# A change to a kernel

A Trainium2 kernel in Tile for eight cores. Each change is traced through the code before it is run; then its result is given, and at the end why.

## The inputs

From the reference program:

~~~python
kernel_name = 'mk_decoder_postln_d1_seqx_r8_51a411'
~~~

The reference program's inputs, by name, type and shape, before any split over the cores:

~~~text
x: bfloat16 [4, 256, 256]
ctx_512: bfloat16 [4, 256, 64]
L0_attn_Wq: bfloat16 [256, 256]
L0_attn_Wk: bfloat16 [256, 64]
L0_attn_Wv: bfloat16 [256, 64]
L0_attn_Wo: bfloat16 [256, 256]
L0_xattn_W0: bfloat16 [8, 64, 32]
L0_xattn_a_self0: bfloat16 [8, 32]
L0_xattn_a_neigh0: bfloat16 [8, 32]
L0_xattn_b0: bfloat16 [8, 32]
L0_xattn_W1: bfloat16 [8, 256, 32]
L0_xattn_a_self1: bfloat16 [8, 32]
L0_xattn_a_neigh1: bfloat16 [8, 32]
L0_xattn_b1: bfloat16 [8, 32]
L0_ffn_gate_w: bfloat16 [256, 8]
L0_ffn_gate_b: bfloat16 [8]
L0_ffn_w1: bfloat16 [8, 256, 1024]
L0_ffn_b1: bfloat16 [8, 1024]
L0_ffn_w2: bfloat16 [8, 1024, 256]
L0_ffn_b2: bfloat16 [8, 256]
~~~

## The kernel

This version passes the check below. Parts that the changes do not touch are left out, as marked.

~~~python
import numpy as np
import concourse.bass as bass
from concourse import mybir
from concourse.kernels.custom_comms.operand import DstId, remote_transfer
from concourse.libnrt import PhysicalAddress, get_dma_mask_from_physical, logical_to_physical_core_id
BF = mybir.dt.bfloat16
F32 = mybir.dt.float32
F32R = mybir.dt.float32r
U32 = mybir.dt.uint32
I32 = mybir.dt.int32
ACT = mybir.ActivationFunctionType
ALU = mybir.AluOpType
AX = mybir.AxisListType
ENG = mybir.EngineType
G8 = [list(range(8))]
ISQ = float(1.0 / np.sqrt(np.float32(8.0)))
def input_shard_spec():
    return {
        "x": (("core_a", "core_b"), None, None),
        "ctx_512": (("core_a", "core_b"), None, None),
    }
def _tables():
# ... lines 23 to 32 left out
    heads = ((row // 8)[:, None] == (row // 8)[None, :]).astype(np.float32)
    grp = ((row[:, None] // 4) == np.arange(8)[None, :]).astype(np.float32)
    rep = ((row[:, None] % 4) == np.arange(4)[None, :]).astype(np.float32)
    hmask = np.concatenate([((row // 32)[:, None] + 4 * kb == np.arange(8)[None, :]) for kb in range(2)], 1).astype(np.float32)
    misc = np.concatenate([maskj, iota, heads, grp, rep, hmask], 1)
    causal, bias = [], []
    for r in range(2):
        causal.append((row[:, None] <= (2 * np.arange(64) + r)[None, :]).astype(np.float32))
        bias.append(np.where(np.arange(256)[None, :] <= (2 * row + r)[:, None], 0.0, -1.0e30).astype(np.float32))
    sel = np.zeros((16, 8, 128), np.float32)
    for h in range(8):
        sel[8 + h, h] = 1.0
    c = np.ascontiguousarray
    return c(rope), c(misc), c(np.stack(causal)), c(np.stack(bias)), sel.reshape(16, 1024)
def _route(arm, rank, sender=None):
    def phys_of(r):
        return logical_to_physical_core_id(arm.logical - arm.logical % 8 + r, arm.node_id_4, trn_type="TRN2")
    phys = phys_of(rank)
    mask = get_dma_mask_from_physical(arm.pa.phys if sender is None else phys_of(sender), phys)
    pa = PhysicalAddress.from_phys(phys)
    return DstId(rid=pa.rid, pnc=pa.pnc), [e for e in range(16) if mask >> e & 1]
def _mask(engines):
    return sum(1 << e for e in engines)
def kernel(tc, ins, outs):
    nc = tc.nc
# ... lines 58 to 64 left out
    with (
        tc.tile_pool(name="sb", bufs=1) as sb,
        tc.tile_pool(name="wk", bufs=3) as wk,
        tc.tile_pool(name="ps_sc", bufs=4, space=bass.MemoryType.PSUM) as ps_sc,
        tc.tile_pool(name="ps_mm", bufs=2, space=bass.MemoryType.PSUM) as ps_mm,
        tc.tile_pool(name="ps_pv", bufs=2, space=bass.MemoryType.PSUM) as ps_pv,
        tc.manual_schedule(),
    ):
        def sct(name):
            return ps_sc.tile([128, 512], F32, name=name, tag="sc")
        def mmt(name):
            return ps_mm.tile([128, 512], F32, name=name, tag="mm")
        def pvt(name):
            return ps_pv.tile([128, 512], F32, name=name, tag="pv")
        wz = sb.tile([128, 512], BF, name="wz")
        nc.vector.memset(wz[:], 0.0)
        identf = sb.tile([128, 128], F32, name="identf")
        nc.gpsimd.memset(identf[:], 0.0)
        nc.gpsimd.affine_select(out=identf[:], in_=identf[:], compare_op=ALU.not_equal, fill=1.0, base=0, pattern=[[-1, 128]], channel_multiplier=1)
        ident = sb.tile([128, 128], BF, name="ident")
        nc.gpsimd.tensor_copy(ident[:], identf[:])
        def busy(dst, n, w=512):
            for _ in range(n):
                nc.tensor.matmul(dst[:, 0:w], lhsT=wz[:, 0:128], rhs=wz[:, 0:w], start=True, stop=True)
        busy(pvt("warm"), 7)
        x_sb = sb.tile([128, 2, 256], BF, name="x_sb")
        nc.sync.dma_start(out=x_sb[:], in_=ins["x"][0].rearrange("(t p) d -> p t d", p=128))
        wkk = sb.tile([128, 2, 64], BF, name="wkk")
        nc.scalar.dma_start(out=wkk[:], in_=ins["L0_attn_Wk"].rearrange("(k p) n -> p k n", p=128))
        wq = sb.tile([128, 2, 256], BF, name="wq")
        nc.scalar.dma_start(out=wq[:], in_=ins["L0_attn_Wq"].rearrange("(k p) n -> p k n", p=128))
        rope = sb.tile([128, 2, 256], F32, name="rope")
        nc.sync.dma_start(out=rope[:], in_=rope_t[:, :].rearrange("p (s n) -> p s n", s=2))
        misc = sb.tile([128, misc_np.shape[1]], F32, name="misc")
        nc.scalar.dma_start(out=misc[:], in_=misc_t[:, :])
        maskj = misc[:, 0:4]
        iota8 = misc[:, 4:12]
        heads = misc[:, 12:140]
        grp8 = misc[0:32, 140:148]
        rep4 = misc[0:32, 148:152]
        hmask = misc[:, 152:168].rearrange("p (b h) -> p b h", b=2)
        wv = sb.tile([128, 2, 64], BF, name="wv")
        nc.scalar.dma_start(out=wv[:], in_=ins["L0_attn_Wv"].rearrange("(k p) n -> p k n", p=128))
        pe_par = nc.tensor.snap(nc.tensor.partition_id() % 2)
        dve_par = nc.vector.snap(nc.vector.partition_id() % 2)
        sp_par = nc.sync.snap(nc.sync.partition_id() % 2)
        pool_par = nc.gpsimd.snap(nc.gpsimd.partition_id() % 2)
        pool_opar = nc.gpsimd.snap(1 - pool_par)
        cmask = sb.tile([128, 64], F32, name="cmask")
        nc.sync.dma_start(out=cmask[:], in_=causal_t[bass.ds(sp_par, 1), :, :].rearrange("a p f -> (a p) f"))
        ctx = sb.tile([128, 2, 64], BF, name="ctx")
        nc.sync.dma_start(out=ctx[:], in_=ins["ctx_512"][0].rearrange("(i two) d -> i two d", two=2))
        w0 = sb.tile([64, 8, 32], BF, name="w0")
        nc.sync.dma_start(out=w0[:], in_=ins["L0_xattn_W0"].rearrange("h f o -> f h o"))
        def bload(key, rows, n, eng=nc.sync):
            t = sb.tile([rows, n], BF, name="bc_" + key)
            ap = ins[key][:]
            if len(ins[key].shape) == 2:
                ap = ap.rearrange("h o -> (h o)")
            eng.dma_start(out=t[:], in_=ap.rearrange("(a n) -> a n", a=1).broadcast_to([rows, n]))
            return t
        arow = sb.tile([8, 128], BF, name="arow")
        for i, key in enumerate(("a_self0", "a_neigh0", "a_self1", "a_neigh1")):
            nc.sync.dma_start(out=arow[2 * i:2 * i + 2, :], in_=ins["L0_xattn_" + key].rearrange("(b h) o -> b (h o)", b=2))
        b0r = bload("L0_xattn_b0", 1, 256, nc.gpsimd)
        selr = sb.tile([128, 8, 128], F32R, name="selr")
        nc.vector.memset(selr[:].bitcast(F32), 0.0)
        t0 = sb.tile([128, 384], F32R, name="t0")
        t1o = sb.tile([128, 128], F32R, name="t1o")
        t1n = sb.tile([128, 128], F32R, name="t1n")
        for t in (t0, t1o, t1n):
            nc.vector.memset(t[:].bitcast(F32), 0.0)
        nc.gpsimd.dma_start(out=selr[0:16].bitcast(F32), in_=sel_t[:, :].rearrange("k (h n) -> k h n", h=8))
        fw1 = sb.tile([128, 8, 2, 1024], BF, name="fw1")
        fw2 = sb.tile([128, 8, 8, 256], BF, name="fw2")
        def wload(e):
            nc.sync.dma_start(out=fw1[:, e], in_=ins["L0_ffn_w1"][e].rearrange("(k p) f -> p k f", p=128))
            nc.sync.dma_start(out=fw2[:, e], in_=ins["L0_ffn_w2"][e].rearrange("(b p) d -> p b d", p=128))
        wload(0)
        wo = sb.tile([64, 4, 256], BF, name="wo")
# ... lines 145 to 147 left out
        xq = sb.tile([128, 256], BF, name="xq")
        nc.sync.dma_start(out=xq[:], in_=ins["x"][0].rearrange("(i two) d -> i two d", two=2)[:, bass.ds(sp_par, 1), :])
        w1g = sb.tile([128, 2, 8, 32], BF, name="w1g")
        for k in range(2):
            nc.sync.dma_start(out=w1g[:, k], in_=ins["L0_xattn_W1"][:, 128 * k:128 * k + 128, :].rearrange("h f o -> f h o"))
        cbias = sb.tile([128, 256], F32, name="cbias")
        nc.sync.dma_start(out=cbias[:], in_=bias_t[bass.ds(sp_par, 1), :, :].rearrange("a p f -> (a p) f"))
        b1r = bload("L0_xattn_b1", 1, 256)
        for e in range(1, 5):
            wload(e)
        gb = bload("L0_ffn_gate_b", 128, 8)
        gw = sb.tile([128, 2, 8], BF, name="gw")
        nc.sync.dma_start(out=gw[:], in_=ins["L0_ffn_gate_w"].rearrange("(k p) e -> p k e", p=128))
        fb1 = sb.tile([64, 128], BF, name="fb1")
        nc.sync.dma_start(out=fb1[:], in_=ins["L0_ffn_b1"].rearrange("e (b p) -> (e b) p", p=128))
        fb2 = sb.tile([8, 256], BF, name="fb2")
        nc.sync.dma_start(out=fb2[:], in_=ins["L0_ffn_b2"][:, :])
        nc.scalar.preload_act_table_set("natural_log_exp_and_others")
        vpad = sb.tile([128, 2, 8 * 144], F32R, name="vpad", tag="vpad")
# ... lines 167 to 169 left out
        eps_t = sb.tile([128, 1], F32, name="eps_t")
        nc.gpsimd.memset(eps_t[:], 1e-5)
        lnbig = sb.tile([128, 1], F32, name="lnbig")
        nc.gpsimd.memset(lnbig[:], float(np.log(1e10)))
        ones_r = sb.tile([1, 128], BF, name="ones_r")
        nc.gpsimd.memset(ones_r[:], 1.0)
        ones_c = sb.tile([128, 1], F32, name="ones_c")
        nc.gpsimd.memset(ones_c[:], 1.0)
        identr = sb.tile([128, 128], F32R, name="identr")
        nc.gpsimd.tensor_copy(identr[:], identf[:])
        wkr = sb.tile([128, 2, 2, 256], BF, name="wkr")
        wk_src = wkk[:].rearrange("p k (g d) -> p (k g) d", g=8)[:, :, None, :].broadcast_to([128, 16, 4, 8])
        wk_src2 = wkk[:].rearrange("p k (g n two) -> p (k g) n two", g=8, two=2)
        nc.vector.tensor_copy(wkr[:, 0].rearrange("p k (g r d) -> p (k g) r d", g=8, r=4), wk_src)
        wk_dst = wkr[:, 1].rearrange("p k (g r n two) -> p (k g) r n two", g=8, r=4, two=2)
        for i in range(2):
            nc.vector.tensor_copy(wk_dst[:, :, :, :, i], wk_src2[:, :, None, :, 1 - i].broadcast_to([128, 16, 4, 4]))
        wqs = sb.tile([128, 2, 256], BF, name="wqs")
        wq_p = wq[:].rearrange("p k (n two) -> p (k n) two", two=2)
        wqs_p = wqs[:].rearrange("p k (n two) -> p (k n) two", two=2)
        for i in range(2):
            nc.scalar.copy(wqs_p[:, :, i], wq_p[:, :, 1 - i])
        xT = sb.tile([128, 2, 256], BF, name="xT")
        for k in range(2):
            tp = ps_mm.tile([128, 256], BF, name="tp", tag="mm")
            for t in range(2):
                nc.tensor.transpose(tp[:, 128 * t:128 * t + 128], x_sb[:, t, 128 * k:128 * k + 128], ident[:])
            nc.vector.tensor_copy(xT[:, k, :], tp[:])
        xTo = xT[:].rearrange("p k (i two) -> p k two i", two=2)
        rope_own = rope[:].rearrange("p s (i two) -> p s two i", two=2)
        kT = sb.tile([128, 2, 256], F32R, name="kT")
        qr = sb.tile([128, 2, 128], F32, name="qr")
        qbd = sb.tile([128, 2, 4, 128], F32R, name="qbd", tag="qbd")
        kps, qps = [], []
        def proj(b):
            kp = mmt("kp") if b == 0 else pvt("kp")
            qp = mmt("qp") if b == 0 else pvt("qp")
            kps.append(kp)
            qps.append(qp)
            for i in range(2):
                for k in range(2):
                    nc.tensor.matmul(kp[:, 256 * i:256 * i + 256], lhsT=wkr[:, i, k, 128 * b:128 * b + 128], rhs=xT[:, k, :], start=(k == 0), stop=(k == 1))
            for i, w in ((0, wq), (1, wqs)):
                for k in range(2):
                    nc.tensor.matmul(qp[:, 128 * i:128 * i + 128], lhsT=w[:, k, 128 * b:128 * b + 128], rhs=xTo[:, k, bass.ds(pe_par, 1), :], start=(k == 0), stop=(k == 1))
        def rotate(b):
            kt = wk.tile([128, 2, 256], F32, name="kt", bufs=2)
            nc.vector.tensor_tensor(kt[:].rearrange("p s n -> p (s n)"), kps[b][:], rope[:].rearrange("p s n -> p (s n)"), op=ALU.mult)
            nc.gpsimd.tensor_tensor(kT[:, b, :], kt[:, 0, :], kt[:, 1, :], op=ALU.add)
            qt = wk.tile([128, 2, 128], F32, name="qt", bufs=2)
            nc.vector.tensor_tensor(qt[:].rearrange("p s (a n) -> p s a n", a=1), qps[b][:, 0:256].rearrange("p (s a n) -> p s a n", s=2, a=1), rope_own[:, :, bass.ds(dve_par, 1), :], op=ALU.mult)
            nc.vector.tensor_tensor(qr[:, b], qt[:, 0, :], qt[:, 1, :], op=ALU.add)
            for j in range(4):
                if j < 2 or (b == 1 and j < 3):
                    nc.vector.tensor_scalar(qbd[:, b, j, :], qr[:, b], maskj[:, j:j + 1], None, op0=ALU.mult)
                elif b == 0:
                    nc.scalar.activation(qbd[:, b, j, :], qr[:, b], ACT.Copy, scale=maskj[:, j:j + 1])
                else:
                    nc.gpsimd.tensor_scalar(qbd[:, b, j, :], qr[:, b], maskj[:, j:j + 1], None, op0=ALU.mult)
        proj(0)
        proj(1)
        vp = qps[1]
        for t in range(2):
            for k in range(2):
                nc.tensor.matmul(vp[:, 256 + 64 * t:320 + 64 * t], lhsT=xT[:, k, 128 * t:128 * t + 128], rhs=wv[:, k, :], start=(k == 0), stop=(k == 1))
        rotate(0)
        cm4 = cmask[:, None, :].broadcast_to([128, 4, 64])
        def qk(b, t, gi):
            sc = sct("sc")
            rows = slice(32 * gi, 32 * gi + 32)
            if t == 0:
                nc.tensor.matmul(sc[:], lhsT=kT[rows, b, 0:128], rhs=qbd[rows, b].rearrange("p j q -> p (j q)"), start=True, stop=True, tile_position=(32 * gi, 0))
            else:
                nc.tensor.matmul(sc[:, 0:256].rearrange("p (j q) -> p j q", j=4), lhsT=kT[rows, b, 128:256], rhs=qbd[rows, b, :, 64:128], start=True, stop=True, tile_position=(32 * gi, 0))
            return sc
        def expo(t, sc):
            w = 128 if t == 0 else 64
            pt = wk.tile([128, 4, w], F32R, name=f"pt{t}", tag=f"pt{t}", bufs=6)
            nc.scalar.activation(pt[:], sc[:, 0:4 * w].rearrange("p (j q) -> p j q", j=4), ACT.Exp, scale=ISQ)
            return pt
        def mask(pt, eng=nc.vector):
            eng.tensor_tensor(pt[:, :, 0:64], pt[:, :, 0:64].bitcast(F32), cm4, op=ALU.mult)
        def pv_acc(b, t, gi, pt):
            g = 4 * b + gi
            lhs = vpad[:, t, 136 * g:136 * g + 128]
            lo = pvs[0][:, 0:256].rearrange("p (j q) -> p j q", j=4)
            hi = pvs[1][:, 0:256].rearrange("p (j q) -> p j q", j=4)
            if t == 0:
                nc.tensor.matmul(lo, lhsT=lhs, rhs=pt[:, :, 0:64], start=(g == 0), stop=(g == 7))
                nc.tensor.matmul(hi, lhsT=lhs, rhs=pt[:, :, 64:128], start=(g == 0), stop=False)
            else:
                nc.tensor.matmul(hi, lhsT=lhs, rhs=pt[:], start=False, stop=(g == 7))
        oT = sb.tile([64, 4, 128], F32R, name="oT")
        def normalise(half):
            src = pvs[half]
            lns = wk.tile([64, 256], F32, name="lns", tag="pt1", bufs=6)
            nc.scalar.activation(lns[:], src[64:128, 0:256], ACT.Ln)
            rs = wk.tile([64, 256], F32, name="rs", tag="pt1", bufs=6)
            nc.scalar.activation(rs[:], lns[:], ACT.Exp, scale=-1.0)
            yield
            nc.vector.tensor_tensor(oT[:, :, 64 * half:64 * half + 64], src[0:64, 0:256].rearrange("p (j q) -> p j q", j=4), rs[:].rearrange("p (j q) -> p j q", j=4), op=ALU.mult)
        tiles = [(b, t, gi) for b, t in ((0, 0), (1, 0), (0, 1), (1, 1)) for gi in range(4)]
        busy(mmt("busy"), 4)
        scs = [qk(*tiles[i]) for i in range(4)]
        pts = [expo(0, sc) for sc in scs]
        prep = ps_mm.tile([128, 392], BF, name="prep", tag="mm")
        for r in range(2):
            nc.tensor.transpose(prep[0:64, 136 + 128 * r:264 + 128 * r], ctx[:, r, :], ident[:])
        for b in range(2):
            nc.tensor.transpose(prep[:, 64 * b:64 * b + 64], w0[:].rearrange("p h o -> p (h o)")[:, 128 * b:128 * b + 128], ident[0:64, 0:64])
        nc.tensor.transpose(prep[:, 128:136], arow[:], ident[0:8, 0:8])
        busy(mmt("busy"), 5)
        rotate(1)
        for t in range(2):
            nc.vector.tensor_copy(vdiag[:, t, :, 0:8], vp[:, 256 + 64 * t:320 + 64 * t].rearrange("p (g d) -> p g d", g=8))
        pvs = [pvt("pva"), pvt("pvb")]
        wor = sb.tile([64, 4, 256], F32R, name="wor")
        for i in range(4):
            mask(pts[i], nc.gpsimd if i == 3 else nc.vector)
        w0T = sb.tile([128, 128], BF, name="w0T")
        av = sb.tile([128, 2, 2, 2, 8], BF, name="av")
        wsn0 = sb.tile([64, 16], F32R, name="wsn0")
        cT = sb.tile([64, 2, 128], BF, name="cT")
        cTr = sb.tile([64, 2, 128], F32R, name="cTr")
        kmx = sb.tile([128, 2], F32, name="kmx")
        qmx = sb.tile([128, 2], F32, name="qmx")
        okf = sb.tile([128, 2], F32, name="okf")
        oki = sb.tile([1, 1], I32, name="oki")
        def bound(stage):
            if stage == 0:
                nc.vector.tensor_reduce(qmx[:], qr[:], axis=AX.X, op=ALU.max, apply_absolute_value=True)
                nc.vector.tensor_reduce(kmx[:], kT[:].bitcast(F32), axis=AX.X, op=ALU.max, apply_absolute_value=True)
                nc.vector.tensor_tensor(qmx[:], qmx[:], kmx[:], op=ALU.mult)
            elif stage == 1:
                bdp = mmt("bdp")
                nc.tensor.matmul(bdp[:, 0:2], lhsT=heads, rhs=qmx[:], start=True, stop=True)
                nc.vector.tensor_scalar(okf[:], bdp[:, 0:2], float(np.float32(60.0 / ISQ)), None, op0=ALU.is_le)
            else:
                okp = mmt("okp")
                nc.tensor.matmul(okp[0:1, 0:2], lhsT=ones_c[:], rhs=okf[:], start=True, stop=True)
                nc.vector.tensor_reduce(oki[:], okp[0:1, 0:2], axis=AX.X, op=ALU.min)
        def spread_s(bank, b, s):
            nc.tensor.matmul(bank[:].rearrange("p (h n) -> p h n", h=2), lhsT=s, rhs=identr[:, 2 * b:2 * b + 2, None].broadcast_to([128, 2, 256]), start=True, stop=False, skip_group_check=True)
        def spread_t(bank, b, t, c0, w):
            for i in range(2):
                nc.tensor.matmul(bank[:, 256 * i + c0:256 * i + c0 + w], lhsT=selr[:, 2 * b + i, :], rhs=t, start=False, stop=False, skip_group_check=True)
        def bend(A, bank, b, c0, c1, eng):
            src = bank[:].rearrange("p (h n) -> p h n", h=2)[:, :, c0:c1]
            if eng is nc.scalar:
                nc.scalar.activation(A[:, 2 * b:2 * b + 2, c0:c1], src, ACT.Relu, scale=-0.8)
            else:
                nc.vector.tensor_scalar(A[:, 2 * b:2 * b + 2, c0:c1], src, 0.0, -0.8, op0=ALU.min, op1=ALU.mult)
        def addback(A, bank, b, c0, c1):
            dst = bank[:].rearrange("p (h n) -> p h n", h=2)[:, :, c0:c1]
            nc.tensor.matmul(dst, lhsT=identr[:], rhs=A[:, 2 * b:2 * b + 2, c0:c1], start=False, stop=False, skip_group_check=True)
        A0 = sb.tile([128, 8, 256], F32R, name="A0", tag="A")
        feat0 = sb.tile([128, 2, 8, 66], BF, name="feat0")
        nc.gpsimd.memset(feat0[:, :, :, 32:33], 1.0)
        nc.gpsimd.memset(feat0[:, :, :, 65:66], 0.0)
        fs0 = sb.tile([128, 2, 8, 32], F32, name="fs0")
        for i in range(4, 22, 2):
            pair = (i, i + 1)
            if i < 16:
                scs = [qk(*tiles[k]) for k in pair]
                pts += [expo(tiles[i][1], sc) for sc in scs]
            if i == 8:
                fp = mmt("fp")
                for r in range(2):
                    nc.tensor.matmul(fp[:, 256 * r:256 * r + 256], lhsT=cT[:, r, :], rhs=w0[:].rearrange("p h o -> p (h o)"), start=True, stop=False)
                    nc.tensor.matmul(fp[:, 256 * r:256 * r + 256], lhsT=ones_r[:], rhs=b0r[:], start=False, stop=True)
            if i == 10:
                wsp = mmt("wsp")
                for b in range(2):
                    nc.tensor.matmul(wsp[0:64, 0:16].rearrange("p (s h) -> p s h", s=2), lhsT=w0T[:, 64 * b:64 * b + 64], rhs=av[:, 0, :, b, :], start=(b == 0), stop=(b == 1))
                nc.vector.tensor_copy(wsn0[:], wsp[0:64, 0:16])
            if i == 12:
                bound(1)
            if i == 14:
                stp = mmt("stp")
                nc.tensor.matmul(stp[0:16, 0:256], lhsT=wsn0[:], rhs=cTr[:].rearrange("p r n -> p (r n)"), start=True, stop=True)
                nc.tensor.matmul(stp[0:16, 256:384].rearrange("p (a n) -> p a n", a=1), lhsT=wsn0[:], rhs=cTr[:, bass.ds(pe_par, 1), :], start=True, stop=True)
            if i == 16:
                w1Tp = ps_sc.tile([128, 2, 256], BF, name="w1Tp", tag="sc")
                for b in range(2):
                    for k in range(2):
                        nc.tensor.transpose(w1Tp[:, b, 128 * k:128 * k + 128], w1g[:, k].rearrange("p h o -> p (h o)")[:, 128 * b:128 * b + 128], ident[:])
                bound(2)
            if i >= 6:
                for k in pair:
                    pv_acc(*tiles[k - 6], pts[k - 6])
            if i < 16:
                for k in pair:
                    mask(pts[k], nc.gpsimd if k in (5, 7, 9, 11, 13) else nc.vector)
            if i == 4:
                nc.vector.tensor_copy(cT[:].rearrange("p r n -> p (r n)"), prep[0:64, 136:392])
                nc.gpsimd.tensor_copy(cTr[:], cT[:])
                nc.vector.tensor_copy(w0T[:], prep[:, 0:128])
                for l in range(2):
                    nc.vector.tensor_tensor(av[:, l], prep[:, 128 + 4 * l:132 + 4 * l].rearrange("p (s b) -> p s b", s=2)[:, :, :, None].broadcast_to([128, 2, 2, 8]), hmask[:, None].broadcast_to([128, 2, 2, 8]), op=ALU.mult)
            if i == 6:
                bound(0)
            if i == 14:
                nc.vector.tensor_copy(t0[0:16], stp[0:16, 0:384])
                nc.gpsimd.tensor_copy(wor[:], wo[:])
                nc.scalar.copy(fs0[:].rearrange("p r h o -> p (r h o)"), fp[:])
            if i == 16:
                okv = nc.values_load(oki[0:1, 0:1], engines=[ENG.PE, ENG.Activation, ENG.DVE], min_val=0, max_val=128)
                norm0, norm1 = normalise(0), normalise(1)
                next(norm0)
                next(norm0, None)
        next(norm1)
        banks0 = {}
        w1T = sb.tile([128, 2, 256], BF, name="w1T")
        def spread0(b):
            banks0[b] = sct("tb")
            spread_s(banks0[b], b, t0[:, 256:384])
            spread_t(banks0[b], b, t0[:, 0:256], 0, 256)
        spread0(0)
        spread0(1)
        bend(A0, banks0[0], 0, 0, 256, nc.vector)
        bend(A0, banks0[1], 1, 0, 256, nc.scalar)
        next(norm1, None)
        nc.scalar.copy(w1T[:], w1Tp[:])
        w1r = sb.tile([128, 2, 272], F32R, name="w1r")
        nc.gpsimd.tensor_copy(w1r[:, :, 0:256], w1g[:].rearrange("p k h o -> p k (h o)"))
        wide = tc.alloc_semaphore("wide")
        with tc.If(okv < 128):
            fs = [wk.tile([128, 2, 256], F32, name="fs", tag="pt0", bufs=6) for _ in range(2)]
            ft = fs[0][:].rearrange("p a n -> p (a n)").rearrange("p (j q) -> p j q", j=4)
            sel32 = [wk.tile([32, 4, 128], F32R, name="sel32", tag="pt0", bufs=6) for _ in range(2)]
            mx = sb.tile([128, 32], F32, name="mx")
            mbd = wk.tile([32, 4, 128], F32R, name="mbd", tag="pt0", bufs=6)
            fe = wk.tile([128, 4, 128], F32R, name="fe", tag="pt0", bufs=6)
            fl = wk.tile([64, 256], F32, name="fl", tag="pt1", bufs=6)
            fp0, fp1 = mmt("fp0"), mmt("fp1")
            finished = {}
            with tc.tile_critical(name="wide", done=finished):
                count = [0]
                def step(eng, ops):
                    if count[0]:
                        eng.wait_ge(wide, count[0])
                    for what, a, kw in ops:
                        last = getattr(eng, what)(*a, **kw)
                    last.then_inc(wide, 1)
                    count[0] += 1
                def op(what, *a, **kw):
                    return (what, a, kw)
                V, S, T = nc.vector, nc.scalar, nc.tensor
                step(V, [op("tensor_copy", sel32[c][:], grp8[:, 4 * c:4 * c + 4, None].broadcast_to([32, 4, 128])) for c in range(2)])
                for g in range(8):
                    rows = slice(32 * (g % 4), 32 * (g % 4) + 32)
                    step(T, [
                        op("matmul", (fp0, fp1)[j // 2][:, 256 * (j % 2):256 * (j % 2) + 256], lhsT=qbd[rows, g // 4, j, :], rhs=kT[rows, g // 4, :], start=(j % 2 == 0), stop=True, tile_position=(32 * (g % 4), 0), skip_group_check=True)
                        for j in range(4)
                    ])
                    for c, fp in enumerate((fp0, fp1)):
                        step(V, [op("tensor_tensor", fs[c][:], fp[:].rearrange("p (j n) -> p j n", j=2), cbias[:, None, :].broadcast_to([128, 2, 256]), op=ALU.add)])
                    step(V, [op("tensor_reduce", mx[:, 4 * g + 2 * c:4 * g + 2 * c + 2], fs[c][:], axis=AX.X, op=ALU.max) for c in range(2)])
                step(T, [op("transpose", fp0[0:32, 0:128], mx[:], identf[:])])
                step(V, [op("scalar_tensor_tensor", mbd[:], fp0[0:32, None, 0:128].broadcast_to([32, 4, 128]), -1.0, rep4[:, :, None].broadcast_to([32, 4, 128]), op0=ALU.mult, op1=ALU.mult)])
                for t in range(2):
                    q0, w = 64 * t, 128 - 64 * t
                    for g in range(8):
                        b, rows = g // 4, slice(32 * (g % 4), 32 * (g % 4) + 32)
                        sc = fp1[:, 0:4 * w].rearrange("p (j q) -> p j q", j=4)
                        step(T, [op("matmul", sc, lhsT=sel32[g // 4][:, g % 4, :], rhs=mbd[:, :, q0:128], start=True, stop=False)])
                        step(T, [op("matmul", sc, lhsT=kT[rows, b, 128 * t:128 * t + 128], rhs=qbd[rows, b, :, q0:128], start=False, stop=True, tile_position=(32 * (g % 4), 0))])
                        step(V, [op("tensor_scalar", ft[:, :, 0:w], sc, 0.0, None, op0=ALU.min)])
                        step(S, [op("activation", fe[:, :, 0:w], ft[:, :, 0:w], ACT.Exp, scale=ISQ)])
                        step(V, [op("tensor_tensor", fe[:, :, 0:64], fe[:, :, 0:64].bitcast(F32), cm4, op=ALU.mult)])
                        lhs = vpad[:, t, 136 * g:136 * g + 128]
                        hi = pvs[1][:, 0:256].rearrange("p (j q) -> p j q", j=4)
                        if t == 0:
                            step(T, [
                                op("matmul", pvs[0][:, 0:256].rearrange("p (j q) -> p j q", j=4), lhsT=lhs, rhs=fe[:, :, 0:64], start=(g == 0), stop=(g == 7)),
                                op("matmul", hi, lhsT=lhs, rhs=fe[:, :, 64:128], start=(g == 0), stop=False),
                            ])
                        else:
                            step(T, [op("matmul", hi, lhsT=lhs, rhs=fe[:, :, 0:64], start=False, stop=(g == 7))])
                for half in range(2):
                    step(S, [op("activation", fl[:], pvs[half][64:128, 0:256], ACT.Ln)])
                    step(S, [op("activation", fl[:], fl[:], ACT.Exp, scale=-1.0)])
                    step(V, [op("tensor_tensor", oT[:, :, 64 * half:64 * half + 64], pvs[half][0:64, 0:256].rearrange("p (j q) -> p j q", j=4), fl[:].rearrange("p (j q) -> p j q", j=4), op=ALU.mult)])
                finished[(wide, count[0])] = [*fs, *sel32, mx, mbd, fe, fl, fp0, fp1, pvs[0], pvs[1], oT]
        yp = mmt("yp")
        nc.tensor.matmul(yp[:, 0:256], lhsT=ident[:], rhs=xq[:], start=True, stop=False)
        for j in range(4):
            nc.tensor.matmul(yp[:, 0:256], lhsT=oT[:, j, :], rhs=wor[:, j, :], start=False, stop=(j == 3))
        for b in (2, 3):
            spread0(b)
        bend(A0, banks0[2], 2, 0, 256, nc.scalar)
        for r in range(2):
            nc.gpsimd.tensor_copy(feat0[:, r, :, 0:32], fs0[:, r])
            nc.gpsimd.tensor_tensor(feat0[:, r, :, 33:65], fs0[:, r], feat0[:, r, :, 0:32], op=ALU.subtract)
        def ln_stats(src, nm, st=None):
            if st is None:
                st = sb.tile([128, 6], F32, name="st" + nm)
                nc.vector.bn_stats(st[:], src)
            mv = sb.tile([128, 2], F32, name="mv" + nm)
            nc.vector.bn_aggr(mv[:], st[:])
            lv = sb.tile([128, 1], F32, name="lv" + nm)
            nc.scalar.activation(lv[:], mv[:, 1:2], ACT.Ln, bias=eps_t[:])
            rstd = sb.tile([128, 1], F32, name="rstd" + nm)
            nc.scalar.activation(rstd[:], lv[:], ACT.Exp, scale=-0.5)
            return mv, rstd
        def layernorm(dst, src, nm, st=None):
            mv, rstd = ln_stats(src, nm, st)
            nc.vector.tensor_scalar(dst, src, mv[:, 0:1], rstd[:], op0=ALU.subtract, op1=ALU.mult)
        x1d = sb.tile([128, 256], F32, name="x1d")
        x1 = sb.tile([128, 256], F32, name="x1")
        st1 = sb.tile([128, 6], F32, name="st1")
        nc.vector.bn_stats(st1[:], yp[:, 0:256])
        mv1 = sb.tile([128, 2], F32, name="mv1")
        nc.vector.bn_aggr(mv1[:], st1[:])
        nc.vector.tensor_scalar(x1d[:], yp[:, 0:256], mv1[:, 0:1], None, op0=ALU.subtract)
        lv1, std1, big1, rstd1 = [sb.tile([128, 1], F32, name=n) for n in ("lv1", "std1", "big1", "rstd1")]
# ... lines 486 to 492 left out
        mk0 = sb.tile([128, 2, 128], F32, name="mk0")
        nc.vector.tensor_scalar(mk0[:], x1v, std1[:], big1[:], op0=ALU.subtract, op1=ALU.mult)
        nc.scalar.activation(rstd1[:], lv1[:], ACT.Exp, scale=-0.5)
        wsp1 = pvt("wsp1")
        for k in range(2):
            for b in range(2):
                nc.tensor.matmul(wsp1[:, 16 * k:16 * k + 16].rearrange("p (s h) -> p s h", s=2), lhsT=w1T[:, b, 128 * k:128 * k + 128], rhs=av[:, 1, :, b, :], start=(b == 0), stop=(b == 1))
        mk1 = sb.tile([128, 2, 128], F32, name="mk1")
        for i, par in enumerate((pool_par, pool_opar)):
            nc.gpsimd.tensor_scalar(mk1[:, i:i + 1, :], x1v[:, bass.ds(par, 1), :], std1[:], big1[:], op0=ALU.subtract, op1=ALU.mult)
        nc.gpsimd.tensor_scalar(x1[:], x1d[:], rstd1[:], None, op0=ALU.mult)
        def gat(l, banks, feats, mk, A, finish):
            mkf = mk[:].rearrange("p r i -> p (r i)")
            nm = sb.tile([128, 8], F32, name=f"nm{l}")
            P = sb.tile([128, 8, 256], BF, name=f"P{l}", tag="P")
            e = sb.tile([128, 9, 256], F32, name=f"e{l}", tag="vpad")
            pos = [mmt("po") for _ in range(2)]
            ptps, PTs = {}, {}
            spun = []
            def spin(n):
                for _ in range(n):
                    spun.append(n)
                    nc.tensor.matmul(pos[1][:, 256:512], lhsT=wz[:, 0:128], rhs=wz[:, 0:256], start=len(spun) == 1, stop=False, skip_group_check=True)
            def te(h):
                nc.vector.tensor_tensor_reduce(out=e[:, h, :], in0=banks[h // 2][:, 256 * (h % 2):256 * (h % 2) + 256], in1=mkf, scale=-1.0, scalar=3.0e38, op0=ALU.add, op1=ALU.min, accum_out=nm[:, h:h + 1])
                nc.scalar.activation(P[:, h, :], e[:, h, :], ACT.Exp, bias=nm[:, h:h + 1], scale=-1.0)
            def pt_pe(hp):
                ptps[hp] = ps_pv.tile([128, 2, 2, 128], BF, name="ptp", tag="pv")
                for hh in range(2):
                    for r in range(2):
                        nc.tensor.transpose(ptps[hp][:, hh, r, :], P[:, 2 * hp + hh, 128 * r:128 * r + 128], ident[:])
            def pt_evac(hp):
                PTs[hp] = wk.tile([128, 2, 2, 128], BF, name="PT", tag="PT")
                nc.vector.tensor_copy(PTs[hp][:], ptps[hp][:])
            def pv(hp):
                pov = pos[hp // 2][:, 0:132].rearrange("p (h c) -> p h c", h=4)
                for hh in range(2):
                    h4, h = 2 * (hp % 2) + hh, 2 * hp + hh
                    for r in range(2):
                        nc.tensor.matmul(pov[:, h4, :], lhsT=PTs[hp][:, hh, r, :], rhs=feats[r][:, h, 0:33], start=(h4 == 0 and r == 0), stop=False, skip_group_check=True)
                        nc.tensor.matmul(pov[:, h4, 0:32], lhsT=PTs[hp][:, hh, r, :], rhs=feats[r][:, h, 33:65], start=False, stop=(r == 1), skip_group_check=True)
            rcs, zs, exs, ms = {}, {}, {}, {}
            def norm_a(half):
                pov = pos[half][:, 0:132].rearrange("p (h c) -> p h c", h=4)
                rcs[half] = sb.tile([128, 4, 1], F32, name=f"rc{l}{half}")
                nc.vector.reciprocal(rcs[half][:], pov[:, :, 32:33])
            def norm_b(half):
                pov = pos[half][:, 0:132].rearrange("p (h c) -> p h c", h=4)
                zs[half] = sb.tile([128, 128], F32, name=f"z{l}{half}")
                nc.vector.tensor_tensor(zs[half][:].rearrange("p (h o) -> p h o", h=4), pov[:, :, 0:32], rcs[half][:].broadcast_to([128, 4, 32]), op=ALU.mult)
                exs[half] = sb.tile([128, 128], F32, name=f"ex{l}{half}")
                nc.scalar.activation(exs[half][:], zs[half][:], ACT.Exp)
            def norm_c(half):
                ms[half] = sb.tile([128, 128], F32, name=f"m{l}{half}")
                if l == 0:
                    (nc.vector if half else nc.gpsimd).tensor_scalar(ms[half][:], zs[half][:], 0.0, None, op0=ALU.max)
                else:
                    nc.vector.scalar_tensor_tensor(ms[half][:], zs[half][:], 0.0, x1[:, 128 * half:128 * half + 128], op0=ALU.max, op1=ALU.add)
            def elu(half, dst):
                nc.vector.scalar_tensor_tensor(dst, exs[half][:], 1.0, ms[half][:], op0=ALU.min, op1=ALU.add)
            if l == 0:
                for h in range(4):
                    te(h)
                    if h == 0:
                        nc.scalar.copy(w1r[:, :, 256:272], wsp1[:, 0:32].rearrange("p (k n) -> p k n", k=2))
            else:
                for b in range(4):
                    spread_t(banks[b], b, t1n[:], 128, 128)
                    bend(A, banks[b], b, 128, 256, nc.scalar if b else nc.vector)
                for b in range(4):
                    addback(A, banks[b], b, 128, 256)
# ... lines 564 to 588 left out
        hT = sb.tile([128, 2, 128], F32R, name="hT")
        def fin0(elu, norm_a, norm_b, norm_c):
            hs, hTps = [], []
            for half in range(2):
                hs.append(sb.tile([128, 128], F32, name=f"h{half}"))
                hTps.append(pvt("hTp"))
            def turn(half):
                elu(half, hs[half][:])
                nc.tensor.transpose(hTps[half][:, 0:128], hs[half][:], identf[:])
            def proj1(k):
                nc.tensor.matmul(t1p[0:16, 0:128], lhsT=w1r[:, k, 256:272], rhs=hT[:, k, :], start=(k == 0), stop=(k == 1))
                nc.tensor.matmul(f1p[:, 0:256], lhsT=hT[:, k, :], rhs=w1r[:, k, 0:256], start=False, stop=(k == 1), skip_group_check=True)
# ... lines 601 to 620 left out
        A1 = sb.tile([128, 8, 256], F32R, name="A1", tag="A")
        fs1 = sb.tile([128, 8, 32], F32, name="fs1")
# ... lines 623 to 629 left out
        f1o = sb.tile([128, 8, 66], BF, name="f1o")
        f1n = sb.tile([128, 8, 66], BF, name="f1n")
        nc.gpsimd.memset(f1o[:, :, 32:33], 1.0)
        nc.gpsimd.memset(f1o[:, :, 65:66], 0.0)
        def split():
            nc.gpsimd.tensor_copy(f1o[:, :, 0:32], fs1[:])
            nc.gpsimd.tensor_tensor(f1o[:, :, 33:65], fs1[:], f1o[:, :, 0:32], op=ALU.subtract)
        def swap(mine, theirs, width, meanwhile=None):
            with tc.collective(replica_groups=G8, shared_outs=[theirs], sems=2) as cc:
                passed = cc.remote_sem_update_broadcast(cc.sems[1]).ins
                for arm in tc.SwitchCoreId([ENG.Pool], n=512):
                    dst, eng = _route(arm, (arm.logical % 8) ^ 1)
                    cc.remote_dma_fused([remote_transfer(dst_ids=[dst], dma_engine_mask=_mask(eng[:width]), remote_sem=cc.sems[0].sem, src=mine, dst=theirs)])
                if meanwhile:
                    meanwhile()
                cc.wait_inc(cc.sems[0], width, acquire=[theirs])
                cc.wait_inc(cc.sems[1], passed.remote_sem_inc(), block_collective=True)
        swap(t1o[0:16], t1n[0:16], 8, split)
        swap(f1o[:], f1n[:], 16)
# ... lines 649 to 651 left out
        x2p = sb.tile([128, 256], F32, name="x2p")
        st2 = sb.tile([128, 2, 6], F32, name="st2")
        def fin1(elu, norm_a, norm_b, norm_c):
            for half in range(2):
                if half:
                    norm_a(1)
                    norm_b(1)
                    norm_c(1)
                part = x2p[:, 128 * half:128 * half + 128]
                elu(half, part)
                nc.vector.bn_stats(st2[:, half, :], part)
        gat(1, banks1, [f1o[:], f1n[:]], mk1, A1, fin1)
        x2 = sb.tile([128, 256], F32, name="x2")
# ... lines 665 to 668 left out
        gwf = sb.tile([128, 2, 8], F32, name="gwf")
        nc.gpsimd.tensor_copy(gwf[:], gw[:])
        b2r = sb.tile([8, 256], F32R, name="b2r")
        nc.gpsimd.tensor_copy(b2r[:], fb2[:])
        b1p = ps_mm.tile([128, 64], BF, name="b1p", tag="mm")
        nc.tensor.transpose(b1p[:], fb1[:], ident[0:64, 0:64])
        b1T = sb.tile([128, 64], F32, name="b1T")
# ... lines 676 to 680 left out
        x2Tb = sb.tile([128, 2, 128], BF, name="x2Tb")
        nc.vector.tensor_copy(x2Tb[:].rearrange("p k n -> p (k n)"), x2Tp[:, 0:256])
        nc.vector.tensor_copy(b1T[:], b1p[:])
        x2T = sb.tile([128, 2, 128], F32, name="x2T")
        nc.vector.tensor_copy(x2T[:].rearrange("p k n -> p (k n)"), x2Tp[:, 0:256])
        hids = []
        def gemm1(e):
            hid = wk.tile([128, 8, 128], BF, name="hid", tag="pt0", bufs=6)
            for q in range(2):
                hp = sct("hp")
                for f in range(4):
                    fb = 4 * q + f
                    for k in range(2):
                        nc.tensor.matmul(hp[:, 128 * f:128 * f + 128], lhsT=fw1[:, e, k, 128 * fb:128 * fb + 128], rhs=x2Tb[:, k, :], start=(k == 0), stop=(k == 1))
                for f in range(4):
                    fb = 4 * q + f
                    nc.scalar.activation(hid[:, fb, :], hp[:, 128 * f:128 * f + 128], ACT.Gelu_apprx_tanh, bias=b1T[:, 8 * e + fb:8 * e + fb + 1])
            hids.append(hid)
# ... lines 699 to 702 left out
        lg = sb.tile([128, 8], F32, name="lg")
        nc.vector.tensor_tensor(lg[:], lgp[:, 0:8], gb[:], op=ALU.add)
        mx8 = sb.tile([128, 8], F32, name="mx8")
        nc.vector.max(mx8[:], lg[:])
        ix8 = sb.tile([128, 8], U32, name="ix8")
        nc.vector.max_index(ix8[:], mx8[:], lg[:])
        ixf = sb.tile([128, 2], F32, name="ixf")
        nc.vector.tensor_copy(ixf[:], ix8[:, 0:2])
        dl = sb.tile([128, 1], F32, name="dl")
        nc.vector.tensor_tensor(dl[:], mx8[:, 0:1], mx8[:, 1:2], op=ALU.subtract)
        th = sb.tile([128, 1], F32, name="th")
        nc.scalar.activation(th[:], dl[:], ACT.Tanh, scale=0.5)
        wt = sb.tile([128, 2], F32, name="wt")
        nc.vector.tensor_scalar(wt[:, 0:1], th[:], 0.5, 0.5, op0=ALU.mult, op1=ALU.add)
        nc.vector.tensor_scalar(wt[:, 1:2], th[:], -0.5, 0.5, op0=ALU.mult, op1=ALU.add)
        oh = sb.tile([128, 2, 8], F32, name="oh")
        for k in range(2):
            nc.vector.tensor_scalar(oh[:, k, :], iota8, ixf[:, k:k + 1], wt[:, k:k + 1], op0=ALU.is_equal, op1=ALU.mult)
        comb = sb.tile([128, 8], F32, name="comb")
        nc.vector.tensor_tensor(comb[:], oh[:, 0, :], oh[:, 1, :], op=ALU.add)
        gemm1(1)
        acc = sb.tile([128, 256], F32, name="acc")
        cbT = sb.tile([8, 128], F32R, name="cbT")
# ... lines 726 to 742 left out
        ob = sb.tile([128, 256], BF, name="ob")
        layernorm(ob[:], acc[:], "3")
        oall = sb.tile([128, 8, 256], BF, name="oall", tag="qbd")
# ... lines 746 to 758 left out
~~~

## The check

Each version is built for the chip and then run in the instruction-level simulator with its race detector on. The run must end, and the outputs must be finite and agree with the reference within bounds. A version can fail by a data race, a semaphore race, a deadlock, NaN or inf, wrong values, a read of memory that it has not written, or a refusal by the build. The simulator fills memory that was never written with NaN and refuses most reads of bytes that still belong to an earlier tile. Tile gives a tile its slot at its first write; tiles of one tag take their slots in the order in which the code first writes them, while other ready work may be reordered; a deadlock over slots is found when the kernel is built.

## Change 1, to the kernel above

~~~diff
--- before.py
+++ after.py
@@ -233,6 +233,22 @@
             for k in range(2):
                 nc.tensor.matmul(vp[:, 256 + 64 * t:320 + 64 * t], lhsT=xT[:, k, 128 * t:128 * t + 128], rhs=wv[:, k, :], start=(k == 0), stop=(k == 1))
         rotate(0)
+        prep = ps_mm.tile([128, 392], BF, name="prep", tag="mm")
+        for r in range(2):
+            nc.tensor.transpose(prep[0:64, 136 + 128 * r:264 + 128 * r], ctx[:, r, :], ident[:])
+        for b in range(2):
+            nc.tensor.transpose(prep[:, 64 * b:64 * b + 64], w0[:].rearrange("p h o -> p (h o)")[:, 128 * b:128 * b + 128], ident[0:64, 0:64])
+        nc.tensor.transpose(prep[:, 128:136], arow[:], ident[0:8, 0:8])
+        preps = sb.tile([128, 392], BF, name="preps")
+        nc.scalar.copy(preps[:, 0:136], prep[:, 0:136])
+        nc.scalar.copy(preps[0:64, 136:392], prep[0:64, 136:392])
+        w0T = preps[:, 0:128]
+        cT = preps[0:64, 136:392].rearrange("p (r n) -> p r n", r=2)
+        av = sb.tile([128, 2, 2, 2, 8], BF, name="av")
+        for l in range(2):
+            nc.gpsimd.tensor_tensor(av[:, l], preps[:, 128 + 4 * l:132 + 4 * l].rearrange("p (s b) -> p s b", s=2)[:, :, :, None].broadcast_to([128, 2, 2, 8]), hmask[:, None].broadcast_to([128, 2, 2, 8]), op=ALU.mult)
+        cTr = sb.tile([64, 2, 128], F32R, name="cTr")
+        nc.gpsimd.tensor_copy(cTr[:], cT)
         cm4 = cmask[:, None, :].broadcast_to([128, 4, 64])
         def qk(b, t, gi):
             sc = sct("sc")
@@ -272,13 +288,14 @@
         busy(mmt("busy"), 4)
         scs = [qk(*tiles[i]) for i in range(4)]
         pts = [expo(0, sc) for sc in scs]
-        prep = ps_mm.tile([128, 392], BF, name="prep", tag="mm")
+        small = mmt("small")
+        for b in range(2):
+            nc.tensor.matmul(small[0:64, 404:420].rearrange("p (s h) -> p s h", s=2), lhsT=w0T[:, 64 * b:64 * b + 64], rhs=av[:, 0, :, b, :], start=(b == 0), stop=(b == 1))
+        fp = mmt("fp")
         for r in range(2):
-            nc.tensor.transpose(prep[0:64, 136 + 128 * r:264 + 128 * r], ctx[:, r, :], ident[:])
-        for b in range(2):
-            nc.tensor.transpose(prep[:, 64 * b:64 * b + 64], w0[:].rearrange("p h o -> p (h o)")[:, 128 * b:128 * b + 128], ident[0:64, 0:64])
-        nc.tensor.transpose(prep[:, 128:136], arow[:], ident[0:8, 0:8])
-        busy(mmt("busy"), 5)
+            nc.tensor.matmul(fp[:, 256 * r:256 * r + 256], lhsT=cT[:, r, :], rhs=w0[:].rearrange("p h o -> p (h o)"), start=True, stop=False)
+            nc.tensor.matmul(fp[:, 256 * r:256 * r + 256], lhsT=ones_r[:], rhs=b0r[:], start=False, stop=True)
+        busy(pvt("busy"), 1)
         rotate(1)
         for t in range(2):
             nc.vector.tensor_copy(vdiag[:, t, :, 0:8], vp[:, 256 + 64 * t:320 + 64 * t].rearrange("p (g d) -> p g d", g=8))
@@ -286,11 +303,7 @@
         wor = sb.tile([64, 4, 256], F32R, name="wor")
         for i in range(4):
             mask(pts[i], nc.gpsimd if i == 3 else nc.vector)
-        w0T = sb.tile([128, 128], BF, name="w0T")
-        av = sb.tile([128, 2, 2, 2, 8], BF, name="av")
         wsn0 = sb.tile([64, 16], F32R, name="wsn0")
-        cT = sb.tile([64, 2, 128], BF, name="cT")
-        cTr = sb.tile([64, 2, 128], F32R, name="cTr")
         kmx = sb.tile([128, 2], F32, name="kmx")
         qmx = sb.tile([128, 2], F32, name="qmx")
         okf = sb.tile([128, 2], F32, name="okf")
@@ -301,13 +314,11 @@
                 nc.vector.tensor_reduce(kmx[:], kT[:].bitcast(F32), axis=AX.X, op=ALU.max, apply_absolute_value=True)
                 nc.vector.tensor_tensor(qmx[:], qmx[:], kmx[:], op=ALU.mult)
             elif stage == 1:
-                bdp = mmt("bdp")
-                nc.tensor.matmul(bdp[:, 0:2], lhsT=heads, rhs=qmx[:], start=True, stop=True)
-                nc.vector.tensor_scalar(okf[:], bdp[:, 0:2], float(np.float32(60.0 / ISQ)), None, op0=ALU.is_le)
+                nc.tensor.matmul(small[:, 384:386], lhsT=heads, rhs=qmx[:], start=True, stop=True)
+                nc.vector.tensor_scalar(okf[:], small[:, 384:386], float(np.float32(60.0 / ISQ)), None, op0=ALU.is_le)
             else:
-                okp = mmt("okp")
-                nc.tensor.matmul(okp[0:1, 0:2], lhsT=ones_c[:], rhs=okf[:], start=True, stop=True)
-                nc.vector.tensor_reduce(oki[:], okp[0:1, 0:2], axis=AX.X, op=ALU.min)
+                nc.tensor.matmul(small[0:1, 386:388], lhsT=ones_c[:], rhs=okf[:], start=True, stop=True)
+                nc.vector.tensor_reduce(oki[:], small[0:1, 386:388], axis=AX.X, op=ALU.min)
         def spread_s(bank, b, s):
             nc.tensor.matmul(bank[:].rearrange("p (h n) -> p h n", h=2), lhsT=s, rhs=identr[:, 2 * b:2 * b + 2, None].broadcast_to([128, 2, 256]), start=True, stop=False, skip_group_check=True)
         def spread_t(bank, b, t, c0, w):
@@ -332,52 +343,36 @@
             if i < 16:
                 scs = [qk(*tiles[k]) for k in pair]
                 pts += [expo(tiles[i][1], sc) for sc in scs]
+            if i == 4:
+                nc.vector.tensor_copy(wsn0[:], small[0:64, 404:420])
             if i == 8:
-                fp = mmt("fp")
-                for r in range(2):
-                    nc.tensor.matmul(fp[:, 256 * r:256 * r + 256], lhsT=cT[:, r, :], rhs=w0[:].rearrange("p h o -> p (h o)"), start=True, stop=False)
-                    nc.tensor.matmul(fp[:, 256 * r:256 * r + 256], lhsT=ones_r[:], rhs=b0r[:], start=False, stop=True)
-            if i == 10:
-                wsp = mmt("wsp")
-                for b in range(2):
-                    nc.tensor.matmul(wsp[0:64, 0:16].rearrange("p (s h) -> p s h", s=2), lhsT=w0T[:, 64 * b:64 * b + 64], rhs=av[:, 0, :, b, :], start=(b == 0), stop=(b == 1))
-                nc.vector.tensor_copy(wsn0[:], wsp[0:64, 0:16])
-            if i == 12:
-                bound(1)
+                nc.tensor.matmul(small[0:16, 0:256], lhsT=wsn0[:], rhs=cTr[:].rearrange("p r n -> p (r n)"), start=True, stop=True)
+                nc.tensor.matmul(small[0:16, 256:384].rearrange("p (a n) -> p a n", a=1), lhsT=wsn0[:], rhs=cTr[:, bass.ds(pe_par, 1), :], start=True, stop=True)
             if i == 14:
-                stp = mmt("stp")
-                nc.tensor.matmul(stp[0:16, 0:256], lhsT=wsn0[:], rhs=cTr[:].rearrange("p r n -> p (r n)"), start=True, stop=True)
-                nc.tensor.matmul(stp[0:16, 256:384].rearrange("p (a n) -> p a n", a=1), lhsT=wsn0[:], rhs=cTr[:, bass.ds(pe_par, 1), :], start=True, stop=True)
-            if i == 16:
-                w1Tp = ps_sc.tile([128, 2, 256], BF, name="w1Tp", tag="sc")
-                for b in range(2):
-                    for k in range(2):
-                        nc.tensor.transpose(w1Tp[:, b, 128 * k:128 * k + 128], w1g[:, k].rearrange("p h o -> p (h o)")[:, 128 * b:128 * b + 128], ident[:])
                 bound(2)
             if i >= 6:
                 for k in pair:
                     pv_acc(*tiles[k - 6], pts[k - 6])
             if i < 16:
                 for k in pair:
-                    mask(pts[k], nc.gpsimd if k in (5, 7, 9, 11, 13) else nc.vector)
-            if i == 4:
-                nc.vector.tensor_copy(cT[:].rearrange("p r n -> p (r n)"), prep[0:64, 136:392])
-                nc.gpsimd.tensor_copy(cTr[:], cT[:])
-                nc.vector.tensor_copy(w0T[:], prep[:, 0:128])
-                for l in range(2):
-                    nc.vector.tensor_tensor(av[:, l], prep[:, 128 + 4 * l:132 + 4 * l].rearrange("p (s b) -> p s b", s=2)[:, :, :, None].broadcast_to([128, 2, 2, 8]), hmask[:, None].broadcast_to([128, 2, 2, 8]), op=ALU.mult)
+                    mask(pts[k], nc.gpsimd if k in (7, 9, 13) else nc.vector)
             if i == 6:
                 bound(0)
+            if i == 12:
+                bound(1)
             if i == 14:
-                nc.vector.tensor_copy(t0[0:16], stp[0:16, 0:384])
                 nc.gpsimd.tensor_copy(wor[:], wo[:])
-                nc.scalar.copy(fs0[:].rearrange("p r h o -> p (r h o)"), fp[:])
-            if i == 16:
-                okv = nc.values_load(oki[0:1, 0:1], engines=[ENG.PE, ENG.Activation, ENG.DVE], min_val=0, max_val=128)
+                nc.scalar.copy(t0[0:16], small[0:16, 0:384])
                 norm0, norm1 = normalise(0), normalise(1)
                 next(norm0)
+                nc.vector.tensor_copy(fs0[:].rearrange("p r h o -> p (r h o)"), fp[:])
                 next(norm0, None)
+        w1Tp = ps_sc.tile([128, 2, 256], BF, name="w1Tp", tag="sc")
+        for b in range(2):
+            for k in range(2):
+                nc.tensor.transpose(w1Tp[:, b, 128 * k:128 * k + 128], w1g[:, k].rearrange("p h o -> p (h o)")[:, 128 * b:128 * b + 128], ident[:])
         next(norm1)
+        okv = nc.values_load(oki[0:1, 0:1], engines=[ENG.PE, ENG.Activation, ENG.DVE], min_val=0, max_val=128)
         banks0 = {}
         w1T = sb.tile([128, 2, 256], BF, name="w1T")
         def spread0(b):
~~~

### Trace

1. The diff, in order.
   - Hunk 1: the `prep` transposes (tag "mm") move to just after `rotate(0)`. ACT copies them into the new SBUF tile `preps`; `w0T` and `cT` become views of it; `av` moves to GpSimd.
   - Hunk 2: `small` (tag "mm") takes the `wsp` product in columns 404:420. `fp` moves up. The second `busy` takes tag "pv" and one matmul.
   - Hunk 3: the old `w0T`, `av`, `cT` and `cTr` tiles go.
   - Hunk 4: `bound` uses `small` 384:386 and 386:388 in place of `bdp` and `okp`.
   - Hunk 5: `wsn0` moves to i=4, the `stp` product goes to `small` 0:384 at i=8, `bound(1)` goes after the masks of i=12, `bound(2)` to i=14, and `normalise(0)` to i=14. `t0` moves to ACT and `fs0` to DVE; masks 5 and 11 move to DVE; `w1Tp` and `values_load` move after the loop.

2. Are the bytes of `preps` written before each read? `preps[:, 0:136]` covers two transposes of [64,128] blocks to [128,64] (0:64, 64:128) and `arow` [8,128] to [128,8] (128:136), on all partitions. `preps[0:64, 136:392]` covers the two `ctx` transposes. The readers are `w0T` 0:128, `av` from 128+4l to 132+4l (at most 136), and `cT` on partitions 0:64 only. Rows 64:128 of 136:392 are never written, and no view reaches them. `fp` takes `cT` and `w0`, both on partitions 0:64. Closed.

3. Are the new operands legal? GpSimd reads `preps`, `hmask` and `cT`, all in SBUF; the Trainium skill's PSUM page bars that engine from PSUM, and none of these is there. ACT reads `prep` as bf16 from PSUM, a read at element alignment, and writes SBUF. `t0[0:16]` is written by ACT as F32R, as `qbd` already is. `fs0` is a DVE copy from PSUM to SBUF. The new SBUF cost is 784 bytes per partition against 256 + 512 removed. Legal.

4. Tag "mm" has two slots, and its first writes run: tp, tp, kp0, qp0, `prep`, `busy`, `small`, `fp`. `prep` waits for a tile that `rotate(0)` reads, and that DVE work precedes it. `busy` takes the other slot and ends with its matmuls. `small` and `fp` then take the two slots once `busy` is done and the two ACT copies have read `prep`. On ACT those copies precede the exps of tiles 0 to 3, and they wait only for transposes. From here to i=14 both slots are held. Does another "mm" tile ask for one meanwhile? `wsp`, `bdp`, `stp` and `okp` are gone; the next are `fp0`, `fp1` and `yp`, after the last readers. No stall.

5. Tag "pv" has two slots: warm, kp1, qp1 (also `vp`), then the new `busy`, then `pva`, `pvb`. At `busy(pvt("busy"), 1)` both kp1 and qp1 are live, since their readers stand in `rotate(1)`, the next line. Is this a cycle? PE stops at that matmul until one slot frees. `rotate(1)` on DVE reads kp1 into `kt` first; it needs the kp1 matmuls (earlier on PE), `rope`, and DVE work of `rotate(0)`. None needs a PE instruction after `busy`. So kp1 is released, `busy` runs, and `pva` and `pvb` follow once `vp` has been copied to `vdiag`. A slot whose release stands later in the code also occurs in printed passing lines: the exp of tile 6 needs the slot of `pts[0]`, freed by `pv_acc` below it in the same trip. The wait is forward only and ends.

6. Columns of `small`. `wsp` writes 404:420 on rows 0:64 (start at b=0, stop at b=1) before the loop; DVE copies it to `wsn0` at i=4. At i=8 two closed matmuls write 0:256 and 256:384 on rows 0:16. At i=12 `bound(1)` writes 384:386, at i=14 `bound(2)` writes 386:388 on row 0. Does a later start=True spoil 0:384 before `t0` is read at i=14? The Trainium skill's PSUM page says such a matmul clears bits over the bank and its quadrants, not data, and no group here is open to be accumulated later. The columns are disjoint, so the data stand.

7. Do two engines meet in the bank of `small`? At i=14 DVE reduces 386:388 and ACT copies 0:384; the skill counts read against read as a collision too. Both go through one tile, and Tile serializes any same-bank pair of two engines within a tensor. At i=12 and i=14 the DVE reads follow their matmuls by data, and the okp product waits for `okf`, so it follows the earlier read. Ordered.

8. `normalise(0)` two trips earlier: is `pvs[0]` finished? `lo` stops at t=0, g=7, which is tile 7. Trip i=12 issues `pv_acc` for tiles 6 and 7; trip i=14 adds tiles 8 and 9, which touch only `hi` in `pvs[1]`. The sum is complete.

9. `lns` and `rs` share tag "pt1" with six slots. Tiles 8 to 13 fill them; 14 and 15 take those of 8 and 9 after `pv_acc` in i=14. `lns` is ninth and needs tile 10, `rs` needs tile 11, both freed by `pv_acc` at i=16, after the Ln in the code. Does PE there wait for ACT or DVE behind that Ln? `pts[10]` and `pts[11]` were exponentiated and masked at i=10. The PE instructions before them need exps and masks that ACT and DVE hold ahead of `normalise(0)`. DVE's `oT` multiply waits for `rs`, but masks 14 and 15 precede it, so the later `pv_acc` calls are fed. `norm1` needs tiles 12 and 13, freed at i=18, before its place. No cycle.

10. Trip i=14 on DVE: the `bound(2)` reduce now stands before masks 14 and 15. It waits for PE's okp product, which waits for `okf` (after mask 12). PE reaches it after two `qk` calls, whose slots come from exps of tiles 10 and 11. Exp 14 waits for `pv_acc(8)`, behind okp. A chain results, without a loop.

11. Remaining moves. `oki` is written at i=14 and loaded after the loop, before `tc.If`. `w1Tp` is written before the two `tb` banks, giving three of four "sc" slots, and is copied to `w1T` before banks 2 and 3. `wsn0` is ready at i=4, before i=8; `cTr` is written by GpSimd well before. `fs0` is filled before the `feat0` lines. Each producer stands first.

12. Nothing found leads to a failure. Parts of `fin0`, `gat` and `_tables` are left out, and nothing here rests on them. The riskiest new access is the "pv" `busy` matmul issued while both slots hold unread tiles; the DVE line `nc.vector.tensor_tensor(kt[:]..., kps[b][:], ...)` closes it, because it frees kp1 without needing later PE work. The forecast is a pass, with the early slot waits as the residual doubt.

Verdict before the run: it passes the check (chance of passing: 83 in 100).

### Result

The version passed the check.

## Why change 1 passed

A near version read memory that it had not written, or went out of bounds:

~~~text
concourse.bass_interp.WorkerFailure: Worker process crashed during simulation: 1 (exit code 1), 2 (exit code 1), 3 (exit code 1), 4 (exit code 1), 5 (exit code 1), 6 (exit code 1), 7 (exit code 1), 8 (exit code 1)
Worker 1 raised RuntimeError: Attempt to read data for psum tensor prep_271 (id: 8) accessed memory that's potentially conflicting with
- kp_237 (line 76, id: 4)
(The other workers' errors are in this exception's `raised`, and on stderr.)
~~~

From that version to this one:

~~~diff
--- before.py
+++ after.py
@@ -241,5 +241,6 @@
         nc.tensor.transpose(prep[:, 128:136], arow[:], ident[0:8, 0:8])
         preps = sb.tile([128, 392], BF, name="preps")
-        nc.scalar.copy(preps[:], prep[:])
+        nc.scalar.copy(preps[:, 0:136], prep[:, 0:136])
+        nc.scalar.copy(preps[0:64, 136:392], prep[0:64, 136:392])
         w0T = preps[:, 0:128]
         cT = preps[0:64, 136:392].rearrange("p (r n) -> p r n", r=2)
~~~

The place most easily broken is the evacuation of `prep`. The `ctx` transposes write `prep[0:64, 136 + 128 * r:264 + 128 * r]`, so rows 64:128 of columns 136:392 are never written by `prep`; that part of the "mm" slot still holds bytes of the earlier tile `kp`.

The near version copied the whole rectangle with `nc.scalar.copy(preps[:], prep[:])`. Its message says the read of `prep_271` touched memory "potentially conflicting with" `kp_237`: the slot's former tile, whose leftover bytes lie in that unwritten corner. The message does not give the columns; the differing lines do, since nothing else changed.

This version reads only what was written: `nc.scalar.copy(preps[:, 0:136], prep[:, 0:136])`, where the `w0` and `arow` transposes cover all 128 partitions, and `nc.scalar.copy(preps[0:64, 136:392], prep[0:64, 136:392])`. The views keep to the same bounds: `w0T` ends at column 128, the `av` reads end at column 136, and `cT` is `preps[0:64, 136:392]`.

The rule, most reads of bytes still belonging to an earlier tile are refused, comes from the stated check and the message. The single `busy(pvt("busy"), 1)` also ended, because `rotate(1)` frees `kp1` without later PE work.

On a chip. No chip run of this version is shown, and a pass in the simulator leaves that open.

The trace in hindsight. The forecast was right, and step 2 decided it: it found that rows 64:128 of 136:392 are unwritten. It spoke of `preps` and its views, though, and did not name the two split copies or the leftover `kp` bytes in `prep` as the danger; the last step ranked the "pv" `busy` first instead.

Step 8 has one false count: "`normalise(0)` two trips earlier". It moves from i=16 to i=14 in a loop that steps by 2, so it comes one trip earlier; the rest of the step argues from i=14 and stands. The slot count of step 9 is right: tag "pt1" holds tiles 8 to 15 with six slots, so `lns` is ninth and takes the third slot, tile 10's, and `rs` takes tile 11's. Its remark that ACT and DVE hold the needed exps and masks leaves out GpSimd, which masks tile 9 at i=8; that mask also stands ahead of `normalise(0)`, so the conclusion is unchanged.

The pass settles the slot doubts over "mm", "pv" and "pt1" for the build and simulator.

To carry over. When a change copies a whole PSUM tile where single parts were copied before, compare the copied rectangle, partitions as well as columns, with what the matmuls or transposes wrote under that tile's name.
